# A change to a kernel

A Trainium2 kernel in raw Bass. Each change is traced through the code before it is run; then its result is given, and at the end why.

## The inputs

The reference program's inputs, by name, type and shape:

~~~text
L0_attn_x: float32 [2, 512, 512]
L0_attn_wq: float32 [512, 4096]
L0_attn_wk: float32 [512, 1024]
L0_attn_wv: float32 [512, 1024]
L0_attn_wo: float32 [4096, 512]
L0_ffn_gate_w: int32 [512, 1792]
L0_ffn_gate_z: int32 [4, 1792]
L0_ffn_gate_s: float32 [4, 1792]
L0_ffn_up_w: int32 [512, 1792]
L0_ffn_up_z: int32 [4, 1792]
L0_ffn_up_s: float32 [4, 1792]
L0_ffn_down_w: int32 [1792, 512]
L0_ffn_down_z: int32 [14, 512]
L0_ffn_down_s: float32 [14, 512]
~~~

## The kernel

This version passes the check below. Parts that the changes do not touch are left out, as marked.

~~~python
from contextlib import ExitStack
import numpy as np
import concourse.bass as bass
from concourse import mybir
F32 = mybir.dt.float32
F32R = mybir.dt.float32r
I32 = mybir.dt.int32
ALU = mybir.AluOpType
ACT = mybir.ActivationFunctionType
P = 128
BATCH, SEQ, HID = 2, 512, 512
TOK = BATCH * SEQ
KT = HID // P
TT = TOK // P
QB = SEQ // P
NKV, GQ = 8, 4
INTER = 1792
NI = INTER // P
PAIRS = NI // 2
EPS = 1e-5
MASKED = -3.0e38
def wait(eng, sem, count):
    if isinstance(count, int) and count <= 0:
        return
    eng.wait_ge(sem, count)
def three_passes(pe, out, stat, mov, first, last):
    pe.matmul(out, stat[1], mov[0], start=first, stop=False)
    pe.matmul(out, stat[0], mov[1], start=False, stop=False)
    return pe.matmul(out, stat[0], mov[0], start=False, stop=last)
class Shared:
    WORK = 11
    ROPE_AT = 9
    RING, DQ = 3, 2
    def __init__(self, nc, ctx):
        sb = lambda name, shape, dt=F32: ctx.enter_context(nc.sbuf_tensor(name, shape, dt))
        sem = lambda name: ctx.enter_context(nc.semaphore(name))
# ... lines 37 to 45 left out
        self.ps = ctx.enter_context(nc.psum_tensor("ps", [P, 8, 512], F32))
# ... lines 47 to 55 left out
    def raw(self, s):
        w, z, sc = (self.work[:, 3 * s + i, :] for i in range(3))
        return w.bitcast(I32), z.bitcast(I32), sc
    def dq(self, q):
        return self.work[:, 3 * self.RING + q, :]
    def gate_up(self, pe, e, kind, ks=range(KT)):
        ii, hf = ORDER[e]
        s, cols = FfnWeights.slot_of(kind, ii), slice(hf * 512, (hf + 1) * 512)
        for k in ks:
            last = three_passes(pe, self.ps[:, 2 * (e % 2) + kind, :], (self.w_hi[:, s, k, :], self.w_lo[:, s, k, :]),
                                (self.xt_hi[:, k, cols], self.xt_lo[:, k, cols]), k == 0, k == KT - 1)
        if ks[-1] == KT - 1:
            last.then_inc(self.gu_ready, 1)
    def silu(self, act, n, e):
        act.wait_ge(self.gu_ready, n * 8 + (2 * e + 1))
        wait(act, self.mid_done, n * 4 + (e - 1))
        act.activation(self.tables[:, e % 2, :], self.ps[:, 2 * (e % 2) + GATE, :], ACT.Silu).then_inc(self.silu_done, 1)
    def middle(self, dve, n, e):
        dve.wait_ge(self.gu_ready, n * 8 + (2 * e + 2))
        dve.wait_ge(self.silu_done, n * 4 + (e + 1))
        dve.tensor_tensor(self.kept[:, e % 2, :], self.tables[:, e % 2, :], self.ps[:, 2 * (e % 2) + UP, :],
                          ALU.mult).then_inc(self.mid_done, 1)
GATE, UP, DOWN = 0, 1, 2
ORDER = [(0, 0), (0, 1), (1, 0), (1, 1)]
FIRST = [(GATE, 0), (UP, 0)]
IN_BODY = [(GATE, 1, 0), (UP, 1, 0), (DOWN, 0, 0), (GATE, 0, 1), (UP, 0, 1), (DOWN, 1, 0)]
IN_LAST = [(GATE, 1, 0), (UP, 1, 0), (DOWN, 0, 0), (DOWN, 1, 0)]
BESIDE = [(0,), (1,), (2, 3), (4, 5)]
BESIDE_LAST = [(0,), (1,), (2,), (3,)]
EARLY = 3
EARLY_LOADS = 5
EARLY_PRODUCTS = 2
EARLY_MIDDLES = 2
ZEROED = 4
class FfnWeights:
    def __init__(self, sh, weights):
        self.sh, self.weights = sh, weights
    @staticmethod
    def slot_of(kind, ii):
        return 4 + ii if kind == DOWN else 2 * ii + kind
    @staticmethod
    def index(n, at):
        return n * 6 + (2 + at)
    @staticmethod
    def piece(at):
        return FIRST[at + 2] if at < 0 else IN_BODY[at][:2]
    @staticmethod
    def ring_slot(at):
        return (2 + at) % Shared.RING
    def load(self, eng, n, at, kind, ii, pair):
        sh, s = self.sh, self.ring_slot(at)
        gate_w, gate_z, gate_s, up_w, up_z, up_s, down_w, down_z, down_s = self.weights
        to_w, to_z, to_s = sh.raw(s)
        wait(eng, sh.w_split, self.index(n, at) - sh.RING + 1)
        cols = bass.ds(pair * (2 * P) + ii * P, P)
        if kind == DOWN:
            row = bass.ds(pair * 2 + ii, 1)
            spread = lambda t: t[row, :].rearrange("a c -> (a c)").partition_broadcast(P)
            eng.dma_start(to_w, down_w[cols, :]).then_inc(sh.raw_in[s], 16)
            eng.dma_start(to_z, spread(down_z)).then_inc(sh.raw_in[s], 16)
            eng.dma_start(to_s, spread(down_s)).then_inc(sh.raw_in[s], 16)
        else:
            w, z, sc = (gate_w, gate_z, gate_s) if kind == GATE else (up_w, up_z, up_s)
            cut = lambda t: t.rearrange("p (k c) -> p k c", k=KT)
            eng.dma_start(cut(to_w), w[:, cols].rearrange("(k p) c -> p k c", p=P)).then_inc(sh.raw_in[s], 16)
            eng.dma_start(cut(to_z), z[:, cols].partition_broadcast(P)).then_inc(sh.raw_in[s], 16)
            eng.dma_start(cut(to_s), sc[:, cols].partition_broadcast(P)).then_inc(sh.raw_in[s], 16)
    def dequantise(self, dve, n, at):
        sh, s, q = self.sh, self.ring_slot(at), at % Shared.DQ
        k = self.index(n, at)
        w, z, sc = sh.raw(s)
        dve.wait_ge(sh.raw_in[s], (n * 2 + ((2 + at) // sh.RING + 1)) * 48)
        wait(dve, sh.w_split, k - sh.DQ + 1)
        dve.tensor_tensor(sh.dq(q), w, z, ALU.subtract).then_inc(sh.zero_off, 1)
        dve.wait_ge(sh.zero_off, k + 1)
        dve.tensor_tensor(sh.dq(q), sh.dq(q), sc, ALU.mult).then_inc(sh.scaled, 1)
    def target(self, kind, ii):
        flat = lambda w: w[:, self.slot_of(kind, ii), :, :].rearrange("p k c -> p (k c)")
        return flat(self.sh.w_hi), flat(self.sh.w_lo)
    def hi(self, act, n, at, kind, ii):
        act.wait_ge(self.sh.scaled, self.index(n, at) + 1)
        act.activation(self.target(kind, ii)[0], self.sh.dq(at % Shared.DQ), ACT.Copy).then_inc(self.sh.w_hi_done, 1)
    def lo(self, pool, n, at, kind, ii):
        hi, lo = self.target(kind, ii)
        pool.wait_ge(self.sh.w_hi_done, self.index(n, at) + 1)
        pool.tensor_tensor(lo, self.sh.dq(at % Shared.DQ), hi.bitcast(F32), ALU.subtract).then_inc(self.sh.w_split, 1)
def ffn_block(nc, sh, fw, x, out):
    gu_ready = sh.gu_ready
    with ExitStack() as ctx:
        sb = lambda name, shape, dt=F32: ctx.enter_context(nc.sbuf_tensor(name, shape, dt))
        sem = lambda name: ctx.enter_context(nc.semaphore(name))
        mid = sh.kept
        mid_hi = sb("mid_hi", [P, 2, TOK], F32R)
        mid_lo = sb("mid_lo", [P, 2, TOK], F32R)
        acc = sb("ffn_acc", [P, TT, HID])
        res = sb("res", [P, TT, HID])
        ps = sh.ps
        ps_down = ps[:, 4:8, :]
        gate_of = lambda t: ps[:, t % 4, :]
        silu_done, mid_done = sh.silu_done, sh.mid_done
        mid_hi_done = sem("mid_hi_done")
        mid_split = sem("mid_split")
        down_ready = sem("down_ready")
        acc_done = sem("acc_done")
        res_in = sem("res_in")
        gate_done = sem("gate_done")
        gated = sem("gated")
        last_joined = sem("last_joined")
        joined = sem("joined")
        stored = sem("stored")
        block = ctx.enter_context(nc.Block())
        def pieces(n, last, e):
            if last:
                return [(at, *IN_LAST[at]) for at in BESIDE_LAST[e]]
            return [(at, *IN_BODY[at]) for at in BESIDE[e] if not (first(n) and at < EARLY)]
        def first(n):
            return isinstance(n, int) and n == 0
        def over_pairs(eng, body):
            body(0, False)
            with eng.Fori(1, PAIRS - 1) as n:
                body(n, False)
            body(PAIRS - 1, True)
        @block.sync
        def _(sp):
            def body(n, last):
                for e in range(4):
                    for at, kind, ii, ahead in pieces(n, last, e):
                        if first(n) and at < EARLY_LOADS:
                            continue
                        fw.load(sp, n, at, kind, ii, n + ahead if ahead else n)
            over_pairs(sp, body)
            sp.dma_start(res[:, :, :], x.rearrange("(t p) h -> p t h", p=P)).then_inc(res_in, 16)
            for t in range(TT):
                if t < TT - 1:
                    sp.wait_ge(joined, t + 1)
                else:
                    sp.wait_ge(last_joined, 1)
                sp.dma_start(out[t * P:(t + 1) * P, :], res[:, t, :]).then_inc(stored, 16)
            sp.wait_ge(stored, 16 * TT)
        @block.tensor
        def _(pe):
            def gate_up(n, e):
                ii = ORDER[e][0]
                for kind in (GATE, UP):
                    wait(pe, sh.w_split, (fw.index(n, kind) if ii else fw.index(n, kind - 3)) + 1)
                    if kind == GATE:
                        wait(pe, silu_done, n * 4 + (e - 1))
                    else:
                        wait(pe, mid_done, n * 4 + (e - 1))
                    sh.gate_up(pe, e, kind)
            def down(after, t, last=False):
                pe.wait_ge(mid_split, after * 4 + (-1 if t < TT // 2 else 0))
                pe.wait_ge(sh.w_split, fw.index(after, -3 if last else -1) + 1)
                pe.wait_ge(acc_done, after * TT + (ZEROED - TT + t - 4 + 1))
                for ii in range(2):
                    done = three_passes(pe, ps_down[:, t % 4, :],
                                        (mid_hi[:, ii, t * P:(t + 1) * P], mid_lo[:, ii, t * P:(t + 1) * P]),
                                        fw.target(DOWN, ii), ii == 0, ii == 1)
                done.then_inc(down_ready, 1)
            def body(n, last):
                for e in range(EARLY_PRODUCTS if first(n) else 0, 4):
                    gate_up(n, e)
                    if e < 2:
                        for t in range(4 * e, 4 * e + 4):
                            down(n, t)
            over_pairs(pe, body)
            for t in range(TT):
                down(PAIRS, t, True)
        @block.scalar
        def _(act):
            def hi_of_mid(n, e):
                ii, hf = ORDER[e]
                act.wait_ge(mid_done, n * 4 + (e + 1))
                if e < 2 and not first(n):
                    act.wait_ge(down_ready, n * TT - (TT - 4 * (e + 1)))
                act.activation(mid_hi[:, ii, hf * 512:(hf + 1) * 512], mid[:, e % 2, :], ACT.Copy).then_inc(mid_hi_done, 1)
            def body(n, last):
                for e in range(4):
                    split = pieces(n, last, e)
                    for at, kind, ii, _ahead in split[:1]:
                        fw.hi(act, n, at, kind, ii)
                    if not first(n) or e >= EARLY_MIDDLES:
                        sh.silu(act, n, e)
                    for at, kind, ii, _ahead in split[1:]:
                        fw.hi(act, n, at, kind, ii)
                    hi_of_mid(n, e)
            over_pairs(act, body)
            for t in range(TT):
                act.wait_ge(acc_done, ZEROED + TT * (PAIRS - 1) + t + 1)
                wait(act, gated, t - 3)
                act.activation(gate_of(t), acc[:, t, :], ACT.Silu).then_inc(gate_done, 1)
        @block.gpsimd
        def _(pool):
            def split_mid(n, e):
                ii, hf = ORDER[e]
                pool.wait_ge(mid_hi_done, n * 4 + (e + 1))
                cols = slice(hf * 512, (hf + 1) * 512)
                pool.tensor_tensor(mid_lo[:, ii, cols], mid[:, e % 2, :], mid_hi[:, ii, cols].bitcast(F32),
                                   ALU.subtract).then_inc(mid_split, 1)
            def body(n, last):
                for e in range(4):
                    for at, kind, ii, _ahead in pieces(n, last, e):
                        fw.lo(pool, n, at, kind, ii)
                    split_mid(n, e)
            for t in range(0, TT, TT // ZEROED):
                pool.memset(acc[:, t:t + TT // ZEROED, :], 0.0).then_inc(acc_done, 1)
            over_pairs(pool, body)
            for t in range(TT - 1):
                if t == 0:
                    pool.wait_ge(res_in, 16)
                pool.wait_ge(gated, t + 1)
                pool.tensor_tensor(res[:, t, :], acc[:, t, :], res[:, t, :], ALU.add).then_inc(joined, 1)
        @block.vector
        def _(dve):
            def accumulate(after, t):
                dve.wait_ge(down_ready, after * TT + (t + 1 - TT))
                dve.tensor_tensor(acc[:, t, :], ps_down[:, t % 4, :], acc[:, t, :], ALU.add).then_inc(acc_done, 1)
            def gate(t):
                dve.wait_ge(gate_done, t + 1)
                dve.tensor_tensor(acc[:, t, :], gate_of(t), sh.y[:, t, :], ALU.mult).then_inc(gated, 1)
            def body(n, last):
                for e in range(4):
                    for at, _kind, _ii, _ahead in pieces(n, last, e):
                        fw.dequantise(dve, n, at)
                    if not first(n) or e >= EARLY_MIDDLES:
                        wait(dve, mid_split, n * 4 + (e - 1))
                        sh.middle(dve, n, e)
                    if e < 2 and not first(n):
                        for t in range(4 * e, 4 * e + 4):
                            accumulate(n, t)
                if first(n):
                    dve.wait_ge(acc_done, ZEROED)
            dve.wait_ge(sh.y_ready, NKV * TT)
            dve.tensor_tensor(sh.y[:, TT - 1, :], ps[:, 7, :], sh.y[:, TT - 1, :], ALU.add)
            over_pairs(dve, body)
            for t in range(TT):
                accumulate(PAIRS, t)
                if t >= 1:
                    gate(t - 1)
            gate(TT - 1)
            dve.wait_ge(res_in, 16)
            dve.wait_ge(gated, TT)
            dve.tensor_tensor(res[:, TT - 1, :], acc[:, TT - 1, :], res[:, TT - 1, :], ALU.add).then_inc(last_joined, 1)
def attention_block(nc, sh, fw, x, wq, wk, wv, wo, cos_in, sin_in, causal_in, keep_in, ident_in):
    K_, Q_, V_, WO_ = 0, 1, 5, 6
    NPIECE = 10
    RING = 5
    UNITS = NKV * BATCH
    ident, xt_hi, xt_lo, y, w_hi, w_lo = sh.ident, sh.xt_hi, sh.xt_lo, sh.y, sh.w_hi, sh.w_lo
    raw = [sh.work[:, s, :] for s in range(RING)]
    roped = sh.work[:, Shared.ROPE_AT:Shared.ROPE_AT + 2, :]
    roped_first = [sh.work[:, Shared.ROPE_AT + row, :] for row in (0, 1, -4, -3)]
    direct = sh.work[:, Shared.ROPE_AT - 2:Shared.ROPE_AT, :]
    xin = y
    PROJ = 7
    TURN = 6
    with ExitStack() as ctx:
        sb = lambda name, shape, dt=F32: ctx.enter_context(nc.sbuf_tensor(name, shape, dt))
        sem = lambda name: ctx.enter_context(nc.semaphore(name))
# ... lines 315 to 340 left out
        ps = sh.ps
# ... lines 342 to 364 left out
        proj_drained = sem("proj_drained")
# ... lines 366 to 369 left out
        rope_split = sem("rope_split")
# ... lines 371 to 386 left out
        def over_heads(eng, body):
            body(0, False)
            with eng.Fori(1, NKV - 1) as g:
                body(g, False)
            body(NKV - 1, True)
        def windows(j):
            return range(0 if j else 1, 2)
        def parts(unit, j):
            return unit * (2 * QB - 1) + (2 * j - 1 if j else 0)
        def load_weight(eng, g, p):
            s = p % RING
            wait(eng, w_split, g * NPIECE + (p - RING + 1))
            if p >= WO_:
                src = wo[bass.ds(g * (GQ * P) + (p - WO_) * P, P), :]
                dst = raw[s][:, :]
            else:
                w, col = (wk, g * P) if p == K_ else (wv, g * P) if p == V_ else (wq, g * (GQ * P) + (p - Q_) * P)
                src = w[:, bass.ds(col, P)].rearrange("(k p) c -> p k c", p=P)
                dst = raw[s][:, :].rearrange("p (k c) -> p k c", k=KT)
            eng.dma_start(dst, src).then_inc(raw_in[s], 16)
        def split_target(g, p):
            if p < WO_:
                flat = lambda w: w[:, p, :, :].rearrange("p k c -> p (k c)")
                return flat(w_hi), flat(w_lo)
            half = (g & 1) * (GQ * HID)
            at = bass.ds(half + (p - WO_) * HID, HID)
            return wo_hi[:, at], wo_lo[:, at]
        def weight_hi(act, g, p):
            act.wait_ge(raw_in[p % RING], g * 32 + (p // RING + 1) * 16)
            act.activation(split_target(g, p)[0], raw[p % RING][:, :], ACT.Copy).then_inc(w_hi_done, 1)
        def weight_lo(pool, g, p):
            pool.wait_ge(w_hi_done, g * NPIECE + (p + 1))
            hi, lo = split_target(g, p)
            pool.tensor_tensor(lo, raw[p % RING][:, :], hi.bitcast(F32), ALU.subtract).then_inc(w_split, 1)
        SPLIT_AT = {(0, 0): (0,), (0, 1): (1,), (0, 2): (2,), (0, 3): (3, 4), (1, 0): (5,), (1, 1): (6,),
                    (1, 2): (7, 8), (1, 3): (9,)}
        FFN_AT = {(0, 3): (-2,), (1, 0): (-1,), (1, 1): (0,), (1, 2): (1,), (1, 3): (2,)}
        def row_of(unit, b, i):
            return roped_first[i % 4] if isinstance(unit, int) and unit == 0 else roped[:, (5 * b + i) % 2, :]
        def before(g, b, j):
            return ((2, 3, 5) if first_unit(g, b) else (1, 3, 5))[j]
        def after(g, b, j):
            return ((None, 4, None) if first_unit(g, b) else (2, 4, None))[j]
        def left(g, b, j):
            return ((1, None, 4) if first_unit(g, b) else (None, 2, 4))[j]
        def first_unit(g, b):
            return isinstance(g, int) and (g, b) == (0, 0)
        BANK = ((0, 1, 2, 0, 1, 2, 0), (1, 2, 0, 1, 2, 0, 1))
        FREE = ((-1, 0, -2), (-2, -1, 0))
        bank = lambda b, k: ps_proj[:, BANK[b][k], :]
        GROUP = TT // 2
        @block.sync
        def _(sp):
            def load_x(tiles):
                for t in tiles:
                    sp.dma_start(xin[:, t, :], x[t * P:(t + 1) * P, :]).then_inc(x_in[t], 16)
            load_x(range(0, GROUP, 2))
            for p in range(2):
                load_weight(sp, 0, p)
            load_x(range(GROUP, TT, 2))
            sp.dma_start(cos[:, :], cos_in).then_inc(table_in, 16)
            sp.dma_start(sin[:, :], sin_in).then_inc(table_in, 16)
            sp.dma_start(causal[:, :], causal_in).then_inc(table_in, 16)
            sp.dma_start(keep[:, :, :], keep_in).then_inc(table_in, 16)
            for p in range(2, NPIECE):
                load_weight(sp, 0, p)
            def body(g, last):
                if not last:
                    for p in range(NPIECE):
                        load_weight(sp, g + 1, p)
            over_heads(sp, body)
            sp.wait_ge(w_split, NKV * NPIECE)
            for at in range(-2, 0):
                fw.load(sp, 0, at, *FIRST[at + 2], 0)
            for at, (kind, ii, pair) in enumerate(IN_BODY[:EARLY_LOADS]):
                fw.load(sp, 0, at, kind, ii, pair)
        @block.tensor
        def _(pe):
            def project(g, unit, b, k):
                wait(pe, w_split, g * NPIECE + (k + 1))
                wait(pe, proj_drained, unit * PROJ + (k - 2 if k >= 3 else FREE[b][k]))
                for t in range(KT):
                    cols = slice(b * SEQ, (b + 1) * SEQ)
                    last = three_passes(pe, bank(b, k), (w_hi[:, k, t, :], w_lo[:, k, t, :]),
                                        (xt_hi[:, t, cols], xt_lo[:, t, cols]), t == 0, t == KT - 1)
                last.then_inc(proj_ready, 1)
            def turn_v(unit, b):
                pe.wait_ge(proj_drained, unit * PROJ + TURN)
                for t in range(QB):
                    last = pe.transpose(bank(b, TURN)[:, t * P:(t + 1) * P], v_t[:, t * P:(t + 1) * P], ident[:, :])
                last.then_inc(proj_ready, 1)
            def scores(n, unit, b, j, heads=range(GQ)):
                wait(pe, exp_done, n * GQ)
                w0 = windows(j)[0]
                for h in heads:
                    wait(pe, rope_split, unit * 5 + (h + 2))
                    q = [t[:, b, h, j * P:(j + 1) * P] for t in (q_hi, q_lo)]
                    k = [t[:, b, (j - 1 + w0) * P:(j + 1) * P] for t in (k_hi, k_lo)]
                    last = three_passes(pe, ps_score[:, h, w0:2, :].rearrange("p w c -> p (w c)"), q, k, True, True)
                    if h == GQ - 1:
                        last.then_inc(scores_ready, 1)
            def turn_probs(n):
                for h in range(GQ):
                    pe.wait_ge(probs_ready, n * GQ + (h + 1))
                    last = pe.transpose(ps_pt[:, h * P:(h + 1) * P], probs[:, h, :], ident[:, :])
                last.then_inc(pt_ready, 1)
            def weigh_values(n, unit, b, j):
                pe.wait_ge(proj_drained, unit * PROJ + PROJ)
                wait(pe, o_split, n)
                for i, w in enumerate(windows(j)):
                    pe.wait_ge(pt_split, parts(unit, j) + (i + 1))
                    v = [t[:, b, j - 1 + w, :] for t in (v_hi, v_lo)]
                    last = three_passes(pe, ps_o[:, :], v, (pt_hi[:, w, :], pt_lo[:, w, :]), i == 0, w == 1)
                last.then_inc(o_ready, 1)
            def project_out(g, b, j):
                if (b, j) == (0, 0):
                    if isinstance(g, int) and g == 0:
                        return
                    owner = g + 1
                else:
                    owner = g
                    wait(pe, w_split, g * NPIECE + NPIECE)
                n = g * 8 + (4 * b + j)
                pe.wait_ge(o_split, n)
                wait(pe, y_added, n - 1)
                par = (j - 1) % 2
                for h in range(GQ):
                    last = three_passes(pe, ps_y[:, :], (o_hi[:, par, h, :], o_lo[:, par, h, :]),
                                        split_target(owner, WO_ + h), h == 0, h == GQ - 1)
                last.then_inc(y_ready, 1)
            def turn_x(group):
                for t in range(group * GROUP, (group + 1) * GROUP):
                    pe.wait_ge(xn_done, t + 1)
                    for k in range(KT):
                        last = pe.transpose(ps[:, t, k * P:(k + 1) * P], xin[:, t, k * P:(k + 1) * P], ident[:, :])
                    last.then_inc(turned, 1)
            def ffn_product(e, kind, ks=range(KT)):
                if ks[0] == 0:
                    pe.wait_ge(sh.w_split, fw.index(0, kind if ORDER[e][0] else kind - 2) + 1)
                    if (e, kind) == (0, GATE):
                        pe.wait_ge(proj_drained, UNITS * PROJ)
                    if (e, kind) == (1, UP):
                        pe.wait_ge(kept_done, UNITS * (2 * QB - 1))
                sh.gate_up(pe, e, kind, ks)
            def project_first():
                cols, out = slice(0, SEQ), bank(0, K_)
                pe.wait_ge(xt_hi_done, GROUP)
                pe.wait_ge(xt_done, 1)
                pe.wait_ge(w_hi_done, 1)
                for t in range(KT):
                    pe.matmul(out, w_hi[:, K_, t, :], xt_hi[:, t, cols], start=t == 0, stop=False)
                pe.wait_ge(w_split, 1)
                for t in range(KT):
                    pe.matmul(out, w_lo[:, K_, t, :], xt_hi[:, t, cols], start=False, stop=False)
                pe.wait_ge(xt_done, GROUP)
                for t in range(KT):
# ... lines 543 to 556 left out
            def body(g, last):
                for b in range(2):
                    unit = g * 2 + b
                    ahead = not (last and b == 1)
                    gn, un, bn = (g, g * 2 + 1, 1) if b == 0 else (g + 1, g * 2 + 2, 0)
                    for j in range(QB):
                        n = g * 8 + (4 * b + j)
                        turn_probs(n)
                        if ahead and j == QB - 1:
                            turn_v(un, bn)
                        if j < QB - 1:
                            scores(n + 1, unit, b, j + 1)
                        elif ahead:
                            scores(n + 1, un, bn, 0)
                        if ahead and j < QB - 1:
                            project(gn, un, bn, before(g, b, j))
                        elif not last:
                            project(g + 1, unit + 2, b, 0)
                        elif not ahead and j < QB - 2:
                            ffn_product(0, (GATE, UP)[j])
                        elif not ahead:
                            ffn_product(1, GATE, range(2) if j < QB - 1 else range(2, KT))
                        project_out(g, b, j)
                        if not ahead and j == QB - 1:
                            ffn_product(1, UP, range(2))
                        weigh_values(n, unit, b, j)
                        if not ahead and j == QB - 1:
                            ffn_product(1, UP, range(2, KT))
                        if ahead and j < QB - 1 and after(g, b, j):
                            project(gn, un, bn, after(g, b, j))
            over_heads(pe, body)
            project_out(NKV - 1, 1, QB)
        @block.scalar
        def _(act):
            def rope_target(b, i):
                return (k_hi[:, b, :], k_lo[:, b, :]) if i == 0 else (q_hi[:, b, i - 1, :], q_lo[:, b, i - 1, :])
            def hi_of_roped(unit, b, i):
                if isinstance(unit, int) and unit == 0:
                    act.wait_ge(rope_sum, i + 1)
                else:
                    act.wait_ge(proj_drained, unit * PROJ + (i + 1))
                act.activation(rope_target(b, i)[0], row_of(unit, b, i), ACT.Copy).then_inc(rope_hi, 1)
            def hi_of_v(unit, b):
                act.wait_ge(proj_ready, unit * PROJ + PROJ)
                act.activation(v_hi[:, b, :, :], bank(b, TURN).rearrange("p (t c) -> p t c", t=QB),
                               ACT.Copy).then_inc(v_hi_done, 1)
            def exps(n):
                act.wait_ge(max_done, n + 1)
                for h in range(GQ):
                    act.activation(probs[:, h, :], ps_score[:, h, 1, :], ACT.Exp, bias=neg_max[:, h:h + 1],
                                   accum_out=total[:, h:h + 1]).then_inc(exp_done, 1)
            def normalise(n):
                act.wait_ge(inv_done, n + 1)
                for h in range(GQ):
                    act.activation(probs[:, h, :], probs[:, h, :], ACT.Copy, scale=inv[:, h:h + 1]).then_inc(probs_ready, 1)
            def hi_of_probs(unit, j):
                for i, w in enumerate(windows(j)):
                    act.wait_ge(kept_done, parts(unit, j) + (i + 1))
                    act.activation(pt_hi[:, w, :], kept[:, w, :], ACT.Copy).then_inc(pt_hi_done, 1)
            def hi_of_o(n, j):
                act.wait_ge(o_ready, n + 1)
                act.activation(o_hi[:, j % 2, :, :], ps_o.rearrange("p (h c) -> p h c", h=GQ), ACT.Copy).then_inc(o_hi_done, 1)
            def root_of_var(group):
                cols = slice(group * GROUP, (group + 1) * GROUP)
                act.wait_ge(var_done, TT // 2 * (group + 1) + group + 1)
                act.activation(root[:, cols], var[:, cols], ACT.Sqrt).then_inc(root_done, 1)
            def hi_of_x(group):
                for t in range(group * GROUP, (group + 1) * GROUP):
                    act.wait_ge(turned, t + 1)
                    act.activation(xt_hi[:, :, t * P:(t + 1) * P],
                                   ps[:, t, :].rearrange("p (k c) -> p k c", k=KT), ACT.Copy).then_inc(xt_hi_done, 1)
            for t in range(1, TT, 2):
                act.dma_start(xin[:, t, :], x[t * P:(t + 1) * P, :]).then_inc(x_in[t], 16)
                if t == GROUP - 1:
                    act.dma_start(ident[:, :], ident_in).then_inc(ident_ld, 16)
            def centre(group):
                for t in range(group * GROUP, (group + 1) * GROUP):
                    act.activation(xin[:, t, :], xin[:, t, :], ACT.Identity, scale=-1.0, bias=mv[:, t, 0:1]).then_inc(centred, 1)
            def scale(group):
                act.wait_ge(newton, 5 * (group + 1))
                for t in range(group * GROUP, (group + 1) * GROUP):
                    act.wait_ge(centred, t - group * GROUP + 1)
                    act.activation(xin[:, t, :], xin[:, t, :], ACT.Copy, scale=rstd[:, t:t + 1]).then_inc(xn_done, 1)
# ... lines 640 to 656 left out
            act.wait_ge(proj_ready, V_ + 1)
            act.activation(v_t[:, :], bank(0, V_), ACT.Copy).then_inc(proj_drained, 1)
            hi_of_v(0, 0)
            exps(0)
# ... lines 661 to 666 left out
            def body(g, last):
                for b in range(2):
                    ahead = not (last and b == 1)
                    unit = g * 2 + b
                    un, bn = (g * 2 + 1, 1) if b == 0 else (g * 2 + 2, 0)
                    for j in range(QB):
                        n = g * 8 + (4 * b + j)
                        more = ahead or j < QB - 1
                        hi_of_probs(unit, j)
                        if more:
                            exps(n + 1)
                        if ahead and j < QB - 1 and left(g, b, j):
                            hi_of_roped(un, bn, left(g, b, j))
                        if ahead and j == QB - 1:
                            hi_of_v(un, bn)
                        if more:
                            normalise(n + 1)
                        if ahead and j < 2:
                            hi_of_roped(un, bn, before(g, b, j))
                        if not last and j == QB - 1:
                            hi_of_roped(unit + 2, b, 0)
                        if last:
                            for at in FFN_AT.get((b, j), ()):
                                fw.hi(act, 0, at, *fw.piece(at))
                        hi_of_o(n, j)
                        if not last:
                            for p in SPLIT_AT[b, j]:
                                if p < WO_:
                                    act.wait_ge(proj_ready, (g * 2 + 1) * PROJ + (p + 1))
                                else:
                                    wait(act, y_ready, g * 8)
                                weight_hi(act, g + 1, p)
            over_heads(act, body)
            act.wait_ge(proj_drained, UNITS * PROJ)
            for e in range(EARLY_MIDDLES):
                sh.silu(act, 0, e)
        @block.gpsimd
        def _(pool):
            def lo_of_roped(unit, b, i):
                pool.wait_ge(rope_hi, unit * 5 + (i + 1))
                hi, lo = (k_hi[:, b, :], k_lo[:, b, :]) if i == 0 else (q_hi[:, b, i - 1, :], q_lo[:, b, i - 1, :])
                pool.tensor_tensor(lo, row_of(unit, b, i), hi.bitcast(F32), ALU.subtract).then_inc(rope_split, 1)
            def lo_of_probs(unit, j):
                for i, w in enumerate(windows(j)):
                    pool.wait_ge(pt_hi_done, parts(unit, j) + (i + 1))
                    pool.tensor_tensor(pt_lo[:, w, :], kept[:, w, :], pt_hi[:, w, :].bitcast(F32),
                                       ALU.subtract).then_inc(pt_split, 1)
            def sum_of_roped(i):
                pool.wait_ge(sin_done, 2 * i + 2)
                pool.wait_ge(proj_drained, i + 1)
                pool.tensor_tensor(roped_first[i % 4], roped_first[i % 4], direct[:, i % 2, :], ALU.add).then_inc(rope_sum, 1)
            pool.wait_ge(xn_done, GROUP)
            for p in range(6):
                weight_lo(pool, 0, p)
            sum_of_roped(0)
            sum_of_roped(1)
            for i in range(5):
                lo_of_roped(0, 0, i)
                if i + 2 < 5:
                    sum_of_roped(i + 2)
            pool.wait_ge(turned, TT)
            pool.memset(y[:, TT - 1, :], 0.0).then_inc(y_zeroed, 1)
            for p in range(WO_, WO_ + 2):
                weight_lo(pool, 0, p)
            lo_of_roped(1, 1, 0)
            for p in range(WO_ + 2, NPIECE):
                weight_lo(pool, 0, p)
            def body(g, last):
                for b in range(2):
                    ahead = not (last and b == 1)
                    unit = g * 2 + b
                    un, bn = (g * 2 + 1, 1) if b == 0 else (g * 2 + 2, 0)
                    for j in range(QB):
                        lo_of_probs(unit, j)
                        if ahead and j < QB - 1 and left(g, b, j):
                            lo_of_roped(un, bn, left(g, b, j))
                        if ahead and j < 2:
                            lo_of_roped(un, bn, before(g, b, j))
                        if not last and j == QB - 1:
                            lo_of_roped(unit + 2, b, 0)
                        if last:
                            for at in FFN_AT.get((b, j), ()):
                                fw.lo(pool, 0, at, *fw.piece(at))
                        if not last:
                            for p in SPLIT_AT[b, j]:
                                weight_lo(pool, g + 1, p)
            over_heads(pool, body)
        @block.vector
        def _(dve):
            def statistics(tiles):
                for t in tiles:
                    dve.wait_ge(x_in[t], 16)
                    dve.bn_stats(stats[:, t, :], xin[:, t, :]).then_inc(stat_done, 1)
                for t in tiles:
                    dve.wait_ge(stat_done, t + 1)
                    dve.bn_aggr(mv[:, t, :], stats[:, t, :]).then_inc(var_done, 1)
            def variance(group):
                c = slice(group * GROUP, (group + 1) * GROUP)
                dve.wait_ge(var_done, GROUP * (group + 1) + group)
                dve.tensor_scalar(var[:, c], mv[:, c, 1], EPS, None, ALU.add).then_inc(var_done, 1)
            def normed(group):
                c = slice(group * GROUP, (group + 1) * GROUP)
                done = 5 * group
                dve.wait_ge(root_done, group + 1)
                dve.reciprocal(r0[:, c], root[:, c]).then_inc(newton, 1)
                dve.wait_ge(newton, done + 1)
                dve.tensor_tensor(r2[:, c], r0[:, c], r0[:, c], ALU.mult).then_inc(newton, 1)
                dve.wait_ge(newton, done + 2)
                dve.tensor_tensor(corr[:, c], r2[:, c], var[:, c], ALU.mult).then_inc(newton, 1)
                dve.wait_ge(newton, done + 3)
                a, k = (-0.5, 1.5) if group == 0 else (0.5, -1.5)
                dve.tensor_scalar(r2[:, c], corr[:, c], a, k, ALU.mult, ALU.add).then_inc(newton, 1)
                dve.wait_ge(newton, done + 4)
                dve.tensor_tensor(rstd[:, c], r0[:, c], r2[:, c], ALU.mult).then_inc(newton, 1)
                if group:
                    return
                dve.wait_ge(newton, done + 5)
                for t in range(group * GROUP, (group + 1) * GROUP):
                    dve.tensor_scalar(xin[:, t, :], xin[:, t, :], mv[:, t, 0:1], rstd[:, t:t + 1],
                                      ALU.subtract, ALU.mult).then_inc(xn_done, 1)
            def lo_of_x(group):
                for t in range(group * GROUP, (group + 1) * GROUP):
                    dve.wait_ge(xt_hi_done, t + 1)
                    dve.tensor_tensor(xt_lo[:, :, t * P:(t + 1) * P], ps[:, t, :].rearrange("p (k c) -> p k c", k=KT),
                                      xt_hi[:, :, t * P:(t + 1) * P].bitcast(F32), ALU.subtract).then_inc(xt_done, 1)
            def drain_v(unit, b):
                dve.wait_ge(proj_ready, unit * PROJ + (V_ + 1))
                dve.tensor_copy(v_t[:, :], bank(b, V_)).then_inc(proj_drained, 1)
            def lo_of_v(unit, b):
                dve.wait_ge(v_hi_done, unit + 1)
                dve.tensor_tensor(v_lo[:, b, :, :], bank(b, TURN).rearrange("p (t c) -> p t c", t=QB),
                                  v_hi[:, b, :, :].bitcast(F32), ALU.subtract).then_inc(proj_drained, 1)
            def rope_first(i):
                half, at = P // 2, bank(0, i)
                dve.wait_ge(proj_ready, i + 1)
                wait(dve, rope_split, i - 3)
                dve.tensor_tensor(roped_first[i % 4][0:half, :], at[half:P, :], sin[half:P, :], ALU.mult).then_inc(sin_done, 1)
                dve.tensor_tensor(roped_first[i % 4][half:P, :], at[0:half, :], sin[0:half, :], ALU.mult).then_inc(sin_done, 1)
                wait(dve, rope_sum, i - 1)
                dve.tensor_tensor(direct[:, i % 2, :], at, cos[:, :], ALU.mult).then_inc(proj_drained, 1)
            def rope(unit, b, i):
                par, half, at = (5 * b + i) % 2, P // 2, bank(b, i)
                dve.wait_ge(proj_ready, unit * PROJ + (i + 1))
                wait(dve, rope_split, unit * 5 + (i - 1))
                dve.tensor_tensor(roped[0:half, par, :], at[half:P, :], sin[half:P, :], ALU.mult).then_inc(sin_done, 1)
                dve.tensor_tensor(roped[half:P, par, :], at[0:half, :], sin[0:half, :], ALU.mult).then_inc(sin_done, 1)
                dve.wait_ge(sin_done, unit * 10 + (2 * i + 2))
                dve.tensor_tensor(at, at, cos[:, :], ALU.mult).then_inc(cos_done, 1)
                dve.wait_ge(cos_done, unit * 5 + (i - 4))
                dve.tensor_tensor(roped[:, par, :], at, roped[:, par, :], ALU.add).then_inc(proj_drained, 1)
            def fold_and_max(n, j):
                dve.wait_ge(scores_ready, n + 1)
                dve.memset(waited[:, :], 0.0)
                own = ps_score[:, :, 1, :]
                over_h = lambda m: m.unsqueeze(1).broadcast_to([P, GQ, P])
                if j:
                    dve.copy_predicated(own, over_h(causal[:, :]).bitcast(I32), ps_score[:, :, 0, :]).then_inc(folded, 1)
                else:
                    dve.tensor_tensor(own, own, over_h(causal[:, :]), ALU.add).then_inc(folded, 1)
                dve.wait_ge(folded, n + 1)
                dve.tensor_reduce(neg_max[:, :], own, mybir.AxisListType.X, ALU.max, negate=True).then_inc(max_done, 1)
            def invert(n):
                dve.wait_ge(exp_done, n * GQ + GQ)
                dve.reciprocal(inv[:, :], total[:, :]).then_inc(inv_done, 1)
            def unfold(n, unit, j):
                dve.wait_ge(pt_ready, n + 1)
                for w in windows(j):
                    dve.tensor_tensor(kept[:, w, :].rearrange("p (h c) -> p h c", h=GQ),
                                      ps_pt.rearrange("p (h c) -> p h c", h=GQ),
                                      keep[:, w, :].unsqueeze(1).broadcast_to([P, GQ, P]), ALU.mult).then_inc(kept_done, 1)
            def lo_of_o(n, j):
                dve.wait_ge(o_hi_done, n + 1)
                dve.tensor_tensor(o_lo[:, j % 2, :, :], ps_o.rearrange("p (h c) -> p h c", h=GQ),
                                  o_hi[:, j % 2, :, :].bitcast(F32), ALU.subtract).then_inc(o_split, 1)
            def add_y(g, b, j):
                if isinstance(g, int) and (g, b, j) == (0, 0, 0):
                    return
                tile = (4 * b + j - 1) % TT
                if isinstance(g, int) and (g, b, j) == (0, 0, 1):
                    dve.wait_ge(y_zeroed, 1)
                dve.wait_ge(y_ready, g * 8 + (4 * b + j))
                if isinstance(g, int) and g == 0 and tile < TT - 1:
                    dve.tensor_copy(y[:, tile, :], ps_y).then_inc(y_added, 1)
                else:
                    dve.tensor_tensor(y[:, tile, :], ps_y, y[:, tile, :], ALU.add).then_inc(y_added, 1)
            statistics(range(0, GROUP))
            variance(0)
# ... lines 854 to 867 left out
            def body(g, last):
                for b in range(2):
                    ahead = not (last and b == 1)
                    unit = g * 2 + b
                    un, bn = (g * 2 + 1, 1) if b == 0 else (g * 2 + 2, 0)
                    for j in range(QB):
                        n = g * 8 + (4 * b + j)
                        more = ahead or j < QB - 1
                        unfold(n, unit, j)
                        if more:
                            fold_and_max(n + 1, (j + 1) % QB)
                        if ahead and j < QB - 1 and left(g, b, j):
                            rope(un, bn, left(g, b, j))
                        if ahead and j == QB - 1:
                            lo_of_v(un, bn)
                        if more:
                            invert(n + 1)
                        if ahead and j < 2:
                            rope(un, bn, before(g, b, j))
                        if ahead and j == 2:
                            drain_v(un, bn)
                        if not last and j == QB - 1:
                            rope(unit + 2, b, 0)
                        if last:
                            for at in FFN_AT.get((b, j), ()):
                                dve.wait_ge(rope_split, UNITS * 5)
                                fw.dequantise(dve, 0, at)
                        add_y(g, b, j)
                        lo_of_o(n, j)
            over_heads(dve, body)
            dve.wait_ge(pt_split, UNITS * (2 * QB - 1))
            for e in range(EARLY_MIDDLES):
                sh.middle(dve, 0, e)
def build(nc, a, out):
    with ExitStack() as ctx:
        sh = Shared(nc, ctx)
        x = a["L0_attn_x"].rearrange("b s h -> (b s) h")
        fw = FfnWeights(sh, [a[f"L0_ffn_{m}_{v}"] for m in ("gate", "up", "down") for v in "wzs"])
        attention_block(nc, sh, fw, x, a["L0_attn_wq"], a["L0_attn_wk"], a["L0_attn_wv"], a["L0_attn_wo"],
                        a["rope_cos"], a["rope_sin"], a["causal"], a["keep"], a["ident"])
        ffn_block(nc, sh, fw, x, out.rearrange("b s h -> (b s) h"))
def shape_constants():
    half = P // 2
    inv_freq = (np.float32(10000.0) ** (-np.arange(half, dtype=np.float32) / np.float32(half))).astype(np.float32)
    angle = inv_freq[:, None] * np.arange(SEQ, dtype=np.float32)[None, :]
# ... lines 913 to 923 left out
def kernel(**inputs):
    import concourse.bacc as bacc
    from concourse.bass_utils import run_bass_kernel_spmd
    nc = bacc.Bacc("TRN2", target_bir_lowering=False, num_devices=1)
    arrays = {name: np.ascontiguousarray(a) for name, a in inputs.items()}
    arrays.update(shape_constants())
    aps = {name: nc.dram_tensor(name, a.shape, mybir.dt.from_np(a.dtype), kind="ExternalInput").ap()
           for name, a in arrays.items()}
    out = nc.dram_tensor("out", (BATCH, SEQ, HID), F32, kind="ExternalOutput").ap()
    build(nc, aps, out)
    r = run_bass_kernel_spmd(nc, [arrays], core_ids=[0])
    return r.results[0]["out"]
~~~

## The check

Each version is built for the chip and then run in the instruction-level simulator with its race detector on. The run must end, and the outputs must be finite and agree with the reference within bounds. A version can fail by a data race, a semaphore race, a deadlock, NaN or inf, wrong values, a read of memory that it has not written, or a refusal by the build. The simulator fills memory that was never written with NaN and refuses most reads of bytes that still belong to an earlier tile.

## Change 1, to the kernel above

~~~diff
--- before.py
+++ after.py
@@ -151,6 +151,7 @@
         res = sb("res", [P, TT, HID])
         ps = sh.ps
         ps_down = ps[:, 4:8, :]
+        HALVES = (slice(0, HID // 2), slice(HID // 2, HID))
         gate_of = lambda t: ps[:, t % 4, :]
         silu_done, mid_done = sh.silu_done, sh.mid_done
         mid_hi_done = sem("mid_hi_done")
@@ -160,6 +161,7 @@
         res_in = sem("res_in")
         gate_done = sem("gate_done")
         gated = sem("gated")
+        last_gated = sem("last_gated")
         last_joined = sem("last_joined")
         joined = sem("joined")
         stored = sem("stored")
@@ -186,12 +188,14 @@
             over_pairs(sp, body)
             sp.dma_start(res[:, :, :], x.rearrange("(t p) h -> p t h", p=P)).then_inc(res_in, 16)
             for t in range(TT):
-                if t < TT - 1:
-                    sp.wait_ge(joined, t + 1)
-                else:
-                    sp.wait_ge(last_joined, 1)
+                if t == TT - 1:
+                    break
+                sp.wait_ge(joined, t + 1)
                 sp.dma_start(out[t * P:(t + 1) * P, :], res[:, t, :]).then_inc(stored, 16)
-            sp.wait_ge(stored, 16 * TT)
+            for i, half in enumerate(HALVES):
+                sp.wait_ge(last_joined, i + 1)
+                sp.dma_start(out[(TT - 1) * P:TT * P, half], res[:, TT - 1, half]).then_inc(stored, 16)
+            sp.wait_ge(stored, 16 * (TT + 1))
         @block.tensor
         def _(pe):
             def gate_up(n, e):
@@ -203,14 +207,15 @@
                     else:
                         wait(pe, mid_done, n * 4 + (e - 1))
                     sh.gate_up(pe, e, kind)
-            def down(after, t, last=False):
+            def down(after, t, last=False, cols=slice(0, HID), place=None):
+                place = t if place is None else place
                 pe.wait_ge(mid_split, after * 4 + (-1 if t < TT // 2 else 0))
                 pe.wait_ge(sh.w_split, fw.index(after, -3 if last else -1) + 1)
-                pe.wait_ge(acc_done, after * TT + (ZEROED - TT + t - 4 + 1))
+                pe.wait_ge(acc_done, after * TT + (ZEROED - TT + place - 4 + 1))
                 for ii in range(2):
-                    done = three_passes(pe, ps_down[:, t % 4, :],
+                    done = three_passes(pe, ps_down[:, place % 4, cols],
                                         (mid_hi[:, ii, t * P:(t + 1) * P], mid_lo[:, ii, t * P:(t + 1) * P]),
-                                        fw.target(DOWN, ii), ii == 0, ii == 1)
+                                        [w[:, cols] for w in fw.target(DOWN, ii)], ii == 0, ii == 1)
                 done.then_inc(down_ready, 1)
             def body(n, last):
                 for e in range(EARLY_PRODUCTS if first(n) else 0, 4):
@@ -219,8 +224,10 @@
                         for t in range(4 * e, 4 * e + 4):
                             down(n, t)
             over_pairs(pe, body)
-            for t in range(TT):
+            for t in range(TT - 1):
                 down(PAIRS, t, True)
+            for i, half in enumerate(HALVES):
+                down(PAIRS, TT - 1, True, half, TT - 1 + i)
         @block.scalar
         def _(act):
             def hi_of_mid(n, e):
@@ -240,10 +247,14 @@
                         fw.hi(act, n, at, kind, ii)
                     hi_of_mid(n, e)
             over_pairs(act, body)
-            for t in range(TT):
+            for t in range(TT - 1):
                 act.wait_ge(acc_done, ZEROED + TT * (PAIRS - 1) + t + 1)
                 wait(act, gated, t - 3)
                 act.activation(gate_of(t), acc[:, t, :], ACT.Silu).then_inc(gate_done, 1)
+            for i, half in enumerate(HALVES):
+                act.wait_ge(acc_done, ZEROED + TT * PAIRS + i)
+                wait(act, gated, TT - 4 + i)
+                act.activation(gate_of(TT - 1 + i)[:, half], acc[:, TT - 1, half], ACT.Silu).then_inc(gate_done, 1)
         @block.gpsimd
         def _(pool):
             def split_mid(n, e):
@@ -288,14 +299,23 @@
             dve.wait_ge(sh.y_ready, NKV * TT)
             dve.tensor_tensor(sh.y[:, TT - 1, :], ps[:, 7, :], sh.y[:, TT - 1, :], ALU.add)
             over_pairs(dve, body)
-            for t in range(TT):
+            for t in range(TT - 1):
                 accumulate(PAIRS, t)
                 if t >= 1:
                     gate(t - 1)
-            gate(TT - 1)
+            t = TT - 1
+            for i, half in enumerate(HALVES):
+                dve.wait_ge(down_ready, PAIRS * TT + i)
+                dve.tensor_tensor(acc[:, t, half], ps_down[:, (t + i) % 4, half], acc[:, t, half], ALU.add).then_inc(acc_done, 1)
+                if i == 0:
+                    gate(t - 1)
             dve.wait_ge(res_in, 16)
-            dve.wait_ge(gated, TT)
-            dve.tensor_tensor(res[:, TT - 1, :], acc[:, TT - 1, :], res[:, TT - 1, :], ALU.add).then_inc(last_joined, 1)
+            for i, half in enumerate(HALVES):
+                dve.wait_ge(gate_done, t + i + 1)
+                dve.tensor_tensor(gate_of(t + i)[:, half], gate_of(t + i)[:, half], sh.y[:, t, half], ALU.mult).then_inc(last_gated, 1)
+            for i, half in enumerate(HALVES):
+                dve.wait_ge(last_gated, i + 1)
+                dve.tensor_tensor(res[:, t, half], gate_of(t + i)[:, half], res[:, t, half], ALU.add).then_inc(last_joined, 1)
 def attention_block(nc, sh, fw, x, wq, wk, wv, wo, cos_in, sin_in, causal_in, keep_in, ident_in):
     K_, Q_, V_, WO_ = 0, 1, 5, 6
     NPIECE = 10
@@ -420,7 +440,8 @@
             pool.tensor_tensor(lo, raw[p % RING][:, :], hi.bitcast(F32), ALU.subtract).then_inc(w_split, 1)
         SPLIT_AT = {(0, 0): (0,), (0, 1): (1,), (0, 2): (2,), (0, 3): (3, 4), (1, 0): (5,), (1, 1): (6,),
                     (1, 2): (7, 8), (1, 3): (9,)}
-        FFN_AT = {(0, 3): (-2,), (1, 0): (-1,), (1, 1): (0,), (1, 2): (1,), (1, 3): (2,)}
+        FFN_AT = {(0, 3): (-1,), (1, 0): (0,), (1, 1): (1,), (1, 2): (2,)}
+        FFN_BEHIND = (0, 2)
         def row_of(unit, b, i):
             return roped_first[i % 4] if isinstance(unit, int) and unit == 0 else roped[:, (5 * b + i) % 2, :]
         def before(g, b, j):
@@ -523,8 +544,8 @@
             def ffn_product(e, kind, ks=range(KT)):
                 if ks[0] == 0:
                     pe.wait_ge(sh.w_split, fw.index(0, kind if ORDER[e][0] else kind - 2) + 1)
-                    if (e, kind) == (0, GATE):
-                        pe.wait_ge(proj_drained, UNITS * PROJ)
+                    if e == 0:
+                        pe.wait_ge(proj_drained, UNITS * PROJ - (1 if kind == GATE else 0))
                     if (e, kind) == (1, UP):
                         pe.wait_ge(kept_done, UNITS * (2 * QB - 1))
                 sh.gate_up(pe, e, kind, ks)
@@ -573,10 +594,12 @@
                         elif not last:
                             project(g + 1, unit + 2, b, 0)
                         elif not ahead and j < QB - 2:
-                            ffn_product(0, (GATE, UP)[j])
+                            ffn_product(0, UP, range(2) if j == 0 else range(2, KT))
                         elif not ahead:
                             ffn_product(1, GATE, range(2) if j < QB - 1 else range(2, KT))
                         project_out(g, b, j)
+                        if last and b == 0 and j == QB - 1:
+                            ffn_product(0, GATE)
                         if not ahead and j == QB - 1:
                             ffn_product(1, UP, range(2))
                         weigh_values(n, unit, b, j)
@@ -689,6 +712,8 @@
                             for at in FFN_AT.get((b, j), ()):
                                 fw.hi(act, 0, at, *fw.piece(at))
                         hi_of_o(n, j)
+                        if last and (b, j) == FFN_BEHIND:
+                            fw.hi(act, 0, -2, *fw.piece(-2))
                         if not last:
                             for p in SPLIT_AT[b, j]:
                                 if p < WO_:
@@ -747,6 +772,8 @@
                         if last:
                             for at in FFN_AT.get((b, j), ()):
                                 fw.lo(pool, 0, at, *fw.piece(at))
+                        if last and (b, j) == FFN_BEHIND:
+                            fw.lo(pool, 0, -2, *fw.piece(-2))
                         if not last:
                             for p in SPLIT_AT[b, j]:
                                 weight_lo(pool, g + 1, p)
@@ -894,6 +921,9 @@
                                 fw.dequantise(dve, 0, at)
                         add_y(g, b, j)
                         lo_of_o(n, j)
+                        if last and (b, j) == FFN_BEHIND:
+                            dve.wait_ge(rope_split, UNITS * 5 - 1)
+                            fw.dequantise(dve, 0, -2)
             over_heads(dve, body)
             dve.wait_ge(pt_split, UNITS * (2 * QB - 1))
             for e in range(EARLY_MIDDLES):
~~~

### Trace

1. Hunks in order.
 - ffn_block: adds the `HALVES` slices (0:256, 256:512) and a semaphore `last_gated`.
 - sync: tile 7 is stored as two halves on `last_joined` 1 and 2; the final `stored` count becomes 16*9.
 - tensor: `down` gains `cols` and `place`; tile 7 runs as two half products with places 7 and 8.
 - scalar: the Silu of tile 7 is split in two, into `gate_of(7)` and `gate_of(8)`.
 - vector: the accumulate, gate and join of tile 7 are split; the gate result stays in PSUM.
 - attention: `FFN_AT` moves every piece one step earlier, and piece -2 goes to the end of (0,2) through `FFN_BEHIND` on ACT, Pool and DVE, with a `rope_split` wait of 79.
 - PE attention: GATE of e=0 moves to (0,3) with a `proj_drained` wait of 111; UP of e=0 is split over (1,0) and (1,1).

2. `down_ready` counts. `down` runs for n = 1..6 with 8 each, so 48; then t = 0..6 give 49..55 and the halves 56 and 57. DVE `accumulate(7,t)` waits 56+t+1-8 = 49+t, so 49..55. The halves wait `PAIRS * TT + i` = 56, 57. Each wait names its own product.

3. `acc_done` counts. Pool gives 4; accumulates for 1..6 bring it to 52; t = 0..6 give 53..59; the halves give 60, 61. ACT waits 53+t for t = 0..6, then `ZEROED + TT * PAIRS + i` = 60, 61. Both match the half that is read next.

4. Do the half products overwrite a PSUM bank still being read? The wait is 56+4-8+place-3 = 49+place. Place 7 waits 56, which is `accumulate(7,3)`, the last reader of bank 7. Place 8 waits 57, which is `accumulate(7,4)`, the last reader of bank 4. DVE reads `ps_down[:, (t + i) % 4, half]`, banks 7 and 4, the same columns. The PSUM page's bank-wide clear by `first_mm` is harmless, because each half has its own bank and PE writes bank 4 while DVE reads bank 7.

5. Operand shapes of `down`: `fw.target` returns two [128,512] views; `w[:, cols]` gives [128,256], the stationary operand is [128,128], and the output is [128,256] inside one bank. The list replaces a tuple and is indexed alike. A full tile uses cols 0:512, as before.

6. Gate banks. ACT writes bank 3 for half 0 after `gated` 4, the read of bank 3 by `gate(3)`. It writes bank 0 for half 1 after `gated` 5, the read of bank 0 by `gate(4)`. Is `gated` 5 reachable? DVE runs `gate(t-1)` after `accumulate(7,t)`, so `gate(4)` runs at t=5, before any half. `gate(6)` follows half 0; it waits `gate_done` 7 from ACT t=6, which needs `acc_done` 59 and `gated` 3. No cycle arises.

7. DVE tail. `gate_done` reaches 8 and 9 with the halves; the waits `t + i + 1` are 8 and 9. The in-place multiply has one PSUM input and one SBUF input (`sh.y`) and an fp32 PSUM output, which respects the PSUM page's limit of one tensor input from PSUM on VectorE. While DVE multiplies in bank 3, ACT may write bank 0: different banks. The join waits `last_gated` 1 and 2, which orders it after the same-engine multiply, as the VectorE page requires of a read after write. `res` was loaded under `res_in`, which DVE waits for.

8. Waits that belonged to removed lines. `gated` now ends at 7; Pool's highest wait is t=6, 7. The old `wait_ge(gated, TT)` is gone with its increment. `joined` reaches 7 and SP waits 1..7. `last_joined` reaches 2. Seven plus two stores give 144 = 16*9. Nothing waits for a count that is no longer made.

9. Attention: may piece -2 write `dq(0)` after `rope_split` 79? `dq(0)` is work row 9, which is `roped` row 0. For unit 15 (b=1) the rows (5+i)%2 are 1,0,1,0,1. The order of `lo_of_roped`: unit 14 ends at 75; 15:0 is 76 (in g=6, b=1, j=3); then with `left`/`before`, 15:1 is 77, 15:2 is 78, 15:3 is 79, 15:4 is 80. The only reader outstanding at 79 uses row 1. Its writer, `rope(15,1,4)`, also uses row 1 and stands earlier on DVE. Row 0 is free. Piece -1 uses row 10 and waits 80.

10. Weight slots. `fw.hi(-2)` overwrites `w_hi` slot 0, the K weights. Their last reader is `project(7,15,1,0)` in g=6. The chain `scaled` ← DVE ← `rope_split` 79 ← rope of 15:3 ← `proj_ready` of k=3 puts the write behind that product on PE's ordered queue. Pieces -1, 0, 1, 2 take slots 1, 2, 3, 4; the products k=1..4 all precede the rope of k=4, covered by 80. Slot 5 (V), which k=5 reads at (0,2), is untouched by these pieces.

11. Piece rings. Dequantise of pieces 0, 1, 2 waits `sh.w_split` 1, 2, 3, each raised by Pool one or two steps earlier. SP's loads need attention `w_split` 80, reached in g=6, and for pieces 1 and 2 `sh.w_split` 1 and 2. `raw_in` waits are 48, 48, 48, 96, 96, in the loading order. `EARLY = 3` still matches pieces 0..2, so the FFN body repeats none.

12. Bank 0 at `proj_drained` 111. Unit 15 raises 106..110 by ropes, 111 by `drain_v` at (0,2), 112 by `lo_of_v` at (0,3). `BANK[1]` puts V (k=5) in projection bank 0 and the turned V (k=6) in bank 1. GATE of e=0 writes bank 0 after `drain_v` has read it; UP writes bank 1 only after 112, and `lo_of_v` itself follows `hi_of_v` through `v_hi_done`. The declaration of `ps_proj` is left out; the printed wait pattern fits banks 0..2. GATE of e=1 (bank 2) comes after UP's wait of 112 on the same queue.

13. Could the new PE wait block at (0,3)? It needs `sh.w_split` 1: Pool's `lo(-2)` at the end of (0,2) ← ACT after `hi_of_o(58)` ← DVE after `lo_of_o(58)`. These need `weigh_values(58)` and `project_out` of (0,2), already issued by PE. Pool's `lo_of_probs` for (0,2) precedes its wait. UP at (1,0) needs `sh.w_split` 2, from the (0,3) steps, whose inputs PE issued by the end of (0,3). No cycle.

14. UP split: `start` falls at k=0 in (1,0), the increment at k=3 in (1,1), and nothing else writes bank 1 between. `gu_ready` order stays GATE0, UP0, GATE1, UP1, so `silu` (1, 3) and `middle` (2, 4) read finished sums.

15. Weighing: no fault was found. The riskiest new access is piece -2 writing `roped` row 0 one rope early, closed by `dve.wait_ge(rope_split, UNITS * 5 - 1)` with the outstanding row being 1; next is GATE in bank 0, closed by the 111 wait. The remaining doubt lies in the unprinted bank declarations. The forecast is a pass.

Verdict before the run: it passes the check (chance of passing: 90 in 100).

### Result

The version passed the check. It also gave the right result on a Trainium2 chip.

## Why change 1 passed

A near version failed with a data race:

~~~text
PsumBankConflict: PSUM bank conflict (core 0): DVE READ(ps) and the earlier PE WRITE(ps) both use PSUM bank 7, partitions 0-31, and nothing orders them: the earlier instruction is PE instruction #4390 and engine DVE is only synchronized with PE instructions through #4384.
Prior Instruction I-4901 :  PE Matmult out=[dt.float32@ps_set+3840:[[4096, 128], [1, 256]]] in=[dt.float32r@w_hi_set+2816:[[3072, 128], [1, 256]], dt.float32r@mid_hi_set+1920:[[2048, 128], [1, 128]]] start_tensor_calc=False stop_tensor_calc=True tile_size=(128, 128) tile_position=(0, 0)  update:S[down_ready]++1
[cut]
~~~

From that version to this one:

~~~diff
--- before.py
+++ after.py
@@ -208,10 +208,11 @@
                         wait(pe, mid_done, n * 4 + (e - 1))
                     sh.gate_up(pe, e, kind)
-            def down(after, t, last=False, cols=slice(0, HID)):
+            def down(after, t, last=False, cols=slice(0, HID), place=None):
+                place = t if place is None else place
                 pe.wait_ge(mid_split, after * 4 + (-1 if t < TT // 2 else 0))
                 pe.wait_ge(sh.w_split, fw.index(after, -3 if last else -1) + 1)
-                pe.wait_ge(acc_done, after * TT + (ZEROED - TT + t - 4 + 1))
+                pe.wait_ge(acc_done, after * TT + (ZEROED - TT + place - 4 + 1))
                 for ii in range(2):
-                    done = three_passes(pe, ps_down[:, t % 4, cols],
+                    done = three_passes(pe, ps_down[:, place % 4, cols],
                                         (mid_hi[:, ii, t * P:(t + 1) * P], mid_lo[:, ii, t * P:(t + 1) * P]),
                                         [w[:, cols] for w in fw.target(DOWN, ii)], ii == 0, ii == 1)
@@ -226,6 +227,6 @@
             for t in range(TT - 1):
                 down(PAIRS, t, True)
-            for half in HALVES:
-                down(PAIRS, TT - 1, True, half)
+            for i, half in enumerate(HALVES):
+                down(PAIRS, TT - 1, True, half, TT - 1 + i)
         @block.scalar
         def _(act):
@@ -253,6 +254,6 @@
             for i, half in enumerate(HALVES):
                 act.wait_ge(acc_done, ZEROED + TT * PAIRS + i)
-                wait(act, gated, TT - 4)
-                act.activation(gate_of(TT - 1)[:, half], acc[:, TT - 1, half], ACT.Silu).then_inc(gate_done, 1)
+                wait(act, gated, TT - 4 + i)
+                act.activation(gate_of(TT - 1 + i)[:, half], acc[:, TT - 1, half], ACT.Silu).then_inc(gate_done, 1)
         @block.gpsimd
         def _(pool):
@@ -306,5 +307,5 @@
             for i, half in enumerate(HALVES):
                 dve.wait_ge(down_ready, PAIRS * TT + i)
-                dve.tensor_tensor(acc[:, t, half], ps_down[:, t % 4, half], acc[:, t, half], ALU.add).then_inc(acc_done, 1)
+                dve.tensor_tensor(acc[:, t, half], ps_down[:, (t + i) % 4, half], acc[:, t, half], ALU.add).then_inc(acc_done, 1)
                 if i == 0:
                     gate(t - 1)
@@ -312,8 +313,8 @@
             for i, half in enumerate(HALVES):
                 dve.wait_ge(gate_done, t + i + 1)
-                dve.tensor_tensor(gate_of(t)[:, half], gate_of(t)[:, half], sh.y[:, t, half], ALU.mult).then_inc(last_gated, 1)
+                dve.tensor_tensor(gate_of(t + i)[:, half], gate_of(t + i)[:, half], sh.y[:, t, half], ALU.mult).then_inc(last_gated, 1)
             for i, half in enumerate(HALVES):
                 dve.wait_ge(last_gated, i + 1)
-                dve.tensor_tensor(res[:, t, half], gate_of(t)[:, half], res[:, t, half], ALU.add).then_inc(last_joined, 1)
+                dve.tensor_tensor(res[:, t, half], gate_of(t + i)[:, half], res[:, t, half], ALU.add).then_inc(last_joined, 1)
 def attention_block(nc, sh, fw, x, wq, wk, wv, wo, cos_in, sin_in, causal_in, keep_in, ident_in):
     K_, Q_, V_, WO_ = 0, 1, 5, 6
~~~

The easiest place to break is splitting tile 7 into two column halves, because separate columns do not make separate PSUM banks. The PSUM page's rule is to guard by bank × quadrant, not by address: a different address in the same bank × quadrant still collides.

In the near version both halves used `t % 4`, so both went to bank 7. Half 1's `acc_done` wait was again 49 + 7 = 56, already met by half 0, so PE started half 1 at once. The message shows this. The PE write at `ps_set+3840` is bank 7 (3584) plus 256, which is half 1. PE #4390 is its sixth and last pass, and DVE is synchronized only through #4384, six earlier. The DVE read is likely half 0's add after `down_ready` 56; the cut text does not print it.

Here `down(PAIRS, TT - 1, True, half, TT - 1 + i)` gives half 1 place 8. `ps_down[:, place % 4, cols]` is then bank 4, and `place - 4 + 1` raises the wait to 57, which is `accumulate(7,4)`, the previous reader of bank 4. DVE follows with `(t + i) % 4`.

The gate has the same shape: `gate_of(TT - 1 + i)` with `gated` 4 and 5 puts ACT's second write in bank 0 while DVE multiplies in bank 3. The near version shared bank 3 there; that conflict was not run. The kernel before the change was safe because each tile had one product, and the next product in its bank waited for that tile's accumulate.

The trace in hindsight. The forecast was right. Step 4 decided it: waits of 56 and 57, banks 7 and 4, "each half has its own bank". Step 6 did the same for the gate, with banks 3 and 0. Recounted: `down_ready` 56 and 57, `acc_done` 60 and 61, `gated` ending at 7, `stored` 144, `rope_split` 79 leaving only row 1 outstanding, `proj_drained` 111 after `drain_v`.



Step 15 ranked the early write to `roped` row 0 as riskiest, while the near run broke at the tile 7 bank; step 4 had already closed that. Step 12 rested on the left-out declaration of `ps_proj`. The pass settles that doubt for the checker, and the chip run gave the right result.

To carry over. When a PSUM product is split by columns so that one engine can read the first part while another writes the second, check that the parts lie in different banks and that each wait counts the last reader of its own bank.
